# A change to a kernel

A Trainium2 kernel in raw Bass. Each change is traced through the code before it is run; then its result is given, and at the end why.

## The inputs

From the reference program:

~~~python
kernel_name = 'mk_lm_tower_d1_tok_ids768_r4_c03f96'
~~~

The reference program's inputs, by name, type and shape:

~~~text
x: int32 [8, 256]
mask_BS_f1_0: float32 [8, 256]
L0_tok_W3: float32 [64, 5, 3]
L0_tok_W5: float32 [64, 5, 5]
L0_tok_W7: float32 [64, 5, 7]
L0_tok_ln_gamma: float32 [192]
L0_tok_ln_beta: float32 [192]
L0_attn_Wq: float32 [192, 256]
L0_attn_Wk: float32 [192, 256]
L0_attn_Wv: float32 [192, 256]
L0_attn_Wo: float32 [256, 192]
L0_attn_Wg: float32 [192, 192]
L0_ffn_router_w: float32 [192, 8]
L0_ffn_w_gate: float32 [8, 192, 192]
L0_ffn_w_up: float32 [8, 192, 192]
L0_ffn_w_down: float32 [8, 192, 192]
L0_ffn_ws_gate: float32 [192, 768]
L0_ffn_ws_up: float32 [192, 768]
L0_ffn_ws_down: float32 [768, 192]
L0_ffn_sg_w: float32 [192, 1]
L0_ffn_sg_b: float32 [1]
~~~

## The kernel

This version passes the check below. Parts that the changes do not touch are left out, as marked.

~~~python
from contextlib import ExitStack
import concourse.bass as bass
import numpy as np
from concourse import mybir
F32 = mybir.dt.float32
F32R = mybir.dt.float32r
I32 = mybir.dt.int32
U32 = mybir.dt.uint32
ALU = mybir.AluOpType
AX = mybir.AxisListType
ACT = mybir.ActivationFunctionType
AX = mybir.AxisListType
P = 128
B, S, D = 8, 256, 192
TILES = B * S // P
GROUPS = 4
GT = TILES // GROUPS
GN = GT * P
HALF = TILES // 2
# ... lines 20 to 23 left out
EXPERTS, HID = 8, 192
# ... lines 25 to 27 left out
SHARED = 768
WARM = 12
SECOND = (4, 5)
HTILES = SHARED // P
CHUNK = 2 * HID
CHUNKS = EXPERTS + 2 * SHARED // CHUNK
ROUTER = 32
WIN_LO = 64
UROWS = WIN_LO + WIN
def pieces(xt, blocks, cols, tok):
    for a, b in ((0, 0), (0, 1), (1, 0), (2, 2), (2, 3)):
        yield xt[:, a, tok], blocks[:, b, cols]
def tower(nc, windows, classes, conv_w, tok_mask, gamma, beta, w_qk, w_vg, w_o, ident_in, w_gu, w_dn, w_sdn,
          w_router, gate_bias, counting, out):
    ctx = ExitStack()
    with ctx:
# ... lines 44 to 49 left out
        bank = [ctx.enter_context(nc.psum_tensor(f"bank{i}", [P, 512], F32)) for i in range(8)]
        h = sb("h", [P, TILES, D])
        ident = sb("ident", [P, P])
# ... lines 53 to 64 left out
        below, steps = count[:, 0:P], count[:, P:P + TILES]
# ... lines 66 to 88 left out
        xn = sa("xn", [P, GT, D])
        xt = sa("xt", [P, 3, GN], F32R)
# ... lines 91 to 109 left out
        x3 = sb("x3", [P, TILES, D + 1])
        x3t = sb("x3t", [P, 3, B * S], F32R)
        hid = sb("hid", [P, HTILES, GN])
        sg = sb("sg", [P, 2, GN])
        wdn = sb("wdn", [P, EXPERTS, 2, D])
        wsdn = sb("wsdn", [P, HTILES, D])
# ... lines 116 to 166 left out
        s_T = sem("s_T")
        s_hi = sem("s_hi")
        s_lo = sem("s_lo")
# ... lines 170 to 196 left out
        s_T3 = sem("s_T3")
        s_hi3 = sem("s_hi3")
# ... lines 199 to 211 left out
        s_scat = [[sem(f"s_scat{k}{half}") for half in range(2)] for k in range(2)]
# ... lines 213 to 218 left out
        s_hid = sem("s_hid")
        s_sdn = sem("s_sdn")
        s_shr = sem("s_shr")
# ... lines 222 to 233 left out
        s_back = [sem(f"s_back{g}") for g in range(GROUPS)]
# ... lines 235 to 250 left out
        def _(sp):
            sp.dma_start(cls[:, :], classes).then_inc(s_cls, 16)
            sp.dma_start(ids[:, 0, :], windows[:, 0:GN]).then_inc(s_win0, 16)
            sp.dma_start(msk[:, :], tok_mask).then_inc(s_msk, 16)
            sp.dma_start(gam[:, :], gamma).then_inc(s_gb, 16)
            sp.dma_start(bet[:, :], beta).then_inc(s_gb, 16)
            sp.dma_start(ident[:, :], ident_in).then_inc(s_idn, 16)
            sp.dma_start(raw_qk, w_qk).then_inc(s_aw, 16)
            sp.dma_start(raw_vg, w_vg).then_inc(s_aw, 16)
            sp.dma_start(wo[:, :, :], w_o).then_inc(s_idn, 16)
            sp.dma_start(ids[:, 1, :], windows[:, GN:2 * GN]).then_inc(s_win, 16)
            sp.dma_start(count[:, :], counting).then_inc(s_cst, 16)
            sp.dma_start(raw_r[:, :, :], w_router).then_inc(s_cst, 16)
            sp.dma_start(gb[:, :], gate_bias).then_inc(s_cst, 16)
            sp.wait_ge(s_const, 1)
            sp.dma_start(sorted_x.rearrange("(s p) d -> p s d", p=P),
                         zero[:, :].unsqueeze(1).to_broadcast([P, SLOTS, D + 1])).then_inc(s_zx, 16)
            sp.wait_ge(s_wlo, 2)
            for g in range(GROUPS):
                if g in (1, 2):
                    sp.wait_ge(s_oh, g)
                    sp.wait_ge(s_win, 16 * g)
                    sp.dma_start(ids[:, (g + 1) % 2, :], windows[:, (g + 1) * GN:(g + 2) * GN]).then_inc(s_win, 16)
                for j in range(LANES):
                    if g:
                        sp.wait_ge(s_glo, LANES * (g - 1) + j + 1)
                    sp.dma_start(stage[:, j, :, :], w_gu[:, LANES * g + j, :, :]).then_inc(s_wst[j], 16)
            sp.wait_ge(s_pv, 8 * GROUPS)
            sp.dma_start(wsdn[:, :, :], w_sdn).then_inc(s_wsdn, 16)
            sp.dma_start(wdn[:, :, :, :], w_dn).then_inc(s_wdn, 16)
            def load(i, odd):
                for j in range(LANES):
                    sp.dma_start(xs[:, odd, j, :], sorted_x[bass.ds((i * LANES + j) * P, P), :]
                                 ).then_inc(s_xl[odd * LANES + j], 16)
            for k in range(2):
                for half in range(2):
                    sp.wait_ge(s_scat[k][half], 16 * HALF)
            load(0, 0)
            load(1, 1)
            sp.wait_ge(s_kept, 1)
            load(2, 0)
            with sp.Fori(0, (ROUNDS - 3) // 2) as n:
                for k in range(2):
                    sp.wait_ge(s_kept, 2 * n + k + 2)
                    load(2 * n + k + 3, 1 - k)
            for odd in range(2):
                sp.wait_ge(s_st[odd], 16 * LANES * ((ROUNDS + 1 - odd) // 2))
            for g in range(GROUPS):
                for k in range(2):
                    row = 1 + (k * GROUPS + g) * GN
                    sp.dma_start(back[k][:, g * GT:(g + 1) * GT, :],
                                 routed[row:row + GN, :].rearrange("(t p) d -> p t d", p=P)).then_inc(s_back[g], 16)
            for t in range(TILES):
                sp.wait_ge(s_sum[1], t + 1)
                sp.wait_ge(s_shr, t + 1)
                sp.dma_start(out[:, t * D:(t + 1) * D], h[:, t, :]).then_inc(s_out, 16)
            sp.wait_ge(s_out, 16 * TILES)
        @block.gpsimd
        def _(pool):
            pool.memset(zero[:, :], 0.0).then_inc(s_const, 1)
            pool.memset(half_neg[:, :], -0.5).then_inc(s_const, 1)
            pool.memset(qz[:, :, :], 0.0).then_inc(s_const, 1)
            def rsqrt(k, g):
                pool.wait_ge(s_ve[k], g + 1)
                out = rstd[:, k, :] if k < 2 else rstd3[:, bass.ds(g * GT, GT)]
                var = var_eps[:, k, :] if k < 2 else var_eps3[:, bass.ds(g * GT, GT)]
                pool.tensor_tensor(out, var, half_neg[:, :], ALU.pow).then_inc(s_rs[k], 1)
            def affine(g, n):
                wait_apart(pool, s_ev, 8 * g + n + 1)
                diag = sT[:, n % 4, :].rearrange("p (b q) -> p b q", q=P)[:, 0::2, :]
                pool.affine_select(out=diag, in_=diag, compare_op=ALU.is_ge, fill=0.0, base=0,
                                   pattern=[[0, 2], [1, P]], channel_multiplier=-1).then_inc(s_mask, 1)
            def low_chunk(g, j):
                pool.wait_ge(s_ghi, LANES * g + j + 1)
                at = bass.ds((LANES * g + j) * CHUNK, CHUNK)
                pool.tensor_tensor(wgu[:, 1::2, at], stage[:, j, :, :], wgu[:, 0::2, at].bitcast(F32),
                                   ALU.subtract).then_inc(s_glo, 1)
            def attention(g, before, more):
                if before:
# ... lines 330 to 343 left out
                if before and more:
# ... lines 345 to 350 left out
            pool.tensor_tensor(wvg[:, 1::2, :], raw_vg, wvg[:, 0::2, :].bitcast(F32), ALU.subtract).then_inc(s_wlo, 1)
            rsqrt(1, 0)
            attention(0, False, True)
            with pool.Fori(1, GROUPS - 1) as g:
                attention(g, True, True)
            attention(GROUPS - 1, True, False)
            low_chunk(GROUPS - 1, 2)
            rsqrt(2, GROUPS - 1)
            pool.wait_ge(s_zx, 16)
            for k in range(2):
                pool.wait_ge(s_pos, k + 1)
                for t in range(TILES):
                    half = t // HALF
                    if k == 0:
                        pool.wait_ge(s_no, 1)
                    elif t % HALF == 0:
                        pool.wait_ge(s_no, 2 + half)
                    pool.indirect_dma_start(out=sorted_x, out_offset=bass.IndirectOffsetOnAxis(
                        ap=pos[:, k, t:t + 1].bitcast(U32), axis=0), in_=x3[:, t, :], in_offset=None,
                        bounds_check=SLOTS * P - 1, oob_is_err=True).then_inc(s_scat[k][half], 16)
# ... lines 371 to 373 left out
                    wait_apart(pool, s_ys, LANES * i + j + 1)
                    pool.indirect_dma_start(out=routed, out_offset=bass.IndirectOffsetOnAxis(
                        ap=dest[:, odd, j:j + 1].bitcast(U32), axis=0), in_=ys[:, odd, j, :], in_offset=None,
                        bounds_check=2 * (TILES + LANES) * P, oob_is_err=True).then_inc(s_st[odd], 16)
            with pool.Fori(0, ROUNDS // 2) as n:
                for k in range(2):
                    store(2 * n + k, k)
            store(ROUNDS - 1, 0)
        @block.scalar
        def _(act):
            act.dma_start(cw[:, :], conv_w).then_inc(s_cw, 16)
            act.wait_ge(s_const, 1)
            act.activation(rstd3[:, 0:1], zero[:, 0:1], ACT.Exp)
            def embed(g):
                for t in range(GT):
                    if t % 2 == 0:
                        act.wait_ge(s_conv, 2 * g + t // 2 + 1)
# ... lines 391 to 398 stand in the diff
                    act.wait_ge(s_proj, 8 * g + m + 1)
                    wait(act, s_phi, 6 * g + (-2, 0, 1, 3)[m])
                    act.activation(xp1[:, m % 2, :], bank[2 + m % 2][:, :], ACT.Copy, bias=1.0).then_inc(s_act, 1)
                    act.activation(ex[:, m % 2, :], bank[2 + m % 2][:, :], ACT.Exp).then_inc(s_act, 1)
            def values_gates(g):
                for t in range(GT):
                    act.wait_ge(s_proj, 8 * g + 5 + t)
                    b = bank[2 + t % 2]
                    v = vp[:, t, :, :].rearrange("p (a b) c -> p a (b c)", b=2)
                    for odd in range(2):
                        act.activation(v[:, :, 3 * HD * odd:3 * HD * odd + HD],
                                       b[:, 0:256].rearrange("p (a b c) -> p a b c", a=2, b=2)[:, :, odd, :],
# ... lines 411 to 419 stand in the diff
                    act.wait_ge(s_sc, 8 * g + n + 1)
                    if n >= 4:
                        act.wait_ge(s_pv, 8 * g + n - 3)
                    act.activation(sT[:, n % 4, :], bank[4 + n % 2][:, 0:384], ACT.Copy).then_inc(s_ev, 1)
                    if n >= 3 and n % 2:
                        numerators(g, n // 2 - 1)
                    if n == 6 and more:
                        high(g + 1)
                    if n == 3 and not more:
                        high3(0)
                    if n in (1, 3, 5) and more or n == 1:
                        high_chunk(g, n // 2 if more else 2)
                    if n == 6 and not more:
                        high3(1)
                numerators(g, 3)
                if not more:
                    high3(2)
# ... lines 437 to 460 left out
            with act.Fori(1, GROUPS - 1) as g:
# ... lines 462 to 465 left out
            attention(GROUPS - 1, False)
# ... lines 467 to 471 left out
            def shared(g, first, behind):
                for m in range(first, behind):
                    act.wait_ge(s_sgu, HTILES * g + m + 1)
                    wait(act, s_hid, HTILES * g + m - 1)
# ... lines 476 to 481 left out
            high3(GROUPS - 1)
            shared(0, 4, 5)
            logits(GROUPS - 1)
# ... lines 485 to 487 left out
            shared(0, 5, HTILES)
            shared(1, 0, HTILES)
            shared(2, 0, HTILES)
# ... lines 491 to 502 left out
            def round_(i, odd, before, more):
# ... lines 504 to 508 left out
                if before:
# ... lines 510 to 521 left out
            shared(3, 0, HTILES)
        @block.vector
        def _(dve):
# ... lines 525 to 535 left out
                dve.wait_ge(s_mv[k], g * GT + GT)
                dve.tensor_scalar(var_eps[:, k, :] if k < 2 else var_eps3[:, bass.ds(g * GT, GT)], mv[:, k, :, 1], eps, None, ALU.add).then_inc(s_ve[k], 1)
                if k == 2:
                    dve.tensor_copy(mean3[:, bass.ds(g * GT, GT)], mv[:, k, :, 0]).then_inc(s_mean, 1)
            def embedding_norm(g, n):
                dve.wait_ge(s_rs[0], g + 1)
                for t in range(GT):
                    dve.scalar_tensor_tensor(out=emb[:, t, :], in0=emb[:, t, :], scalar=mv[:, 0, t, 0:1],
                                             in1=gam[:, :], op0=ALU.subtract, op1=ALU.mult).then_inc(s_gam, 1)
                for t in range(GT):
                    dve.wait_ge(s_gam, GT * g + t + 1)
                    dve.scalar_tensor_tensor(out=tile_of(h, g, t)[:, 0, :], in0=emb[:, t, :],
                                             scalar=rstd[:, 0, t:t + 1],
                                             in1=bet[:, :], op0=ALU.mult, op1=ALU.add).then_inc(s_h0, 1)
                wait_apart(dve, s_h0, GT * g + GT)
            def normed(g):
                dve.wait_ge(s_rs[1], g + 1)
                for t in range(GT):
# ... lines 554 to 561 stand in the diff
                for m in (2 * pair, 2 * pair + 1):
                    dve.wait_ge(s_act, 8 * g + 2 * m + 2)
                    parts = [(kphi[:, pair, :], slice(0, P))] if m % 2 == 0 else \
                        [(qz[0:HD, 2 * pair, :], slice(0, HD)), (qz[HD:P, 2 * pair + 1, :], slice(HD, P))]
                    for dst, r in parts:
                        dve.scalar_tensor_tensor(out=dst, in0=ex[r, m % 2, :], scalar=1.0, in1=xp1[r, m % 2, :],
                                                 op0=ALU.min, op1=ALU.max).then_inc(s_phi, 1)
            def reciprocals(g):
                dve.wait_ge(s_denT, g + 1)
                for odd in range(2):
                    dve.tensor_scalar(den[:, :, odd::2, 0],
                                      bank[4 + odd][:, 384:384 + 2 * GT].rearrange("p (t c) -> p t c", t=GT),
                                      1e-6, None, ALU.max).then_inc(s_den, 1)
                dve.wait_ge(s_den, 2 * g + 2)
                dve.reciprocal(rec[:, :, :, 0], den[:, :, :, 0]).then_inc(s_rec, 1)
                dve.wait_ge(s_rec, g + 1)
                dve.tensor_copy(recB[:, :, :, :], rec[:, :, :, :].to_broadcast([P, GT, HEADS, HD])).then_inc(s_recB, 1)
            def divide(g):
# ... lines 580 to 585 left out
            def gated(g):
                for t in range(GT):
                    dve.wait_ge(s_wo, 2 * g + t // 2 + 1)
                    b = bank[2 + t // 2]
                    gg = gate_of(g, t)[:, 0, :]
                    dve.scalar_tensor_tensor(out=gg, in0=gg, scalar=1.0,
                                             in1=b[:, (t % 2) * D:(t % 2 + 1) * D], op0=ALU.add,
                                             op1=ALU.mult).then_inc(s_wog, 1)
            def residual(g):
                for t in range(GT):
                    hh = tile_of(h, g, t)
                    dve.wait_ge(s_wog, 4 * g + t + 1)
                    dve.scalar_tensor_tensor(out=hh, in0=gate_of(g, t), scalar=0.5, in1=hh, op0=ALU.mult,
                                             op1=ALU.add).then_inc(s_res, 1)
            def normed3(g):
                dve.wait_ge(s_mean, g + 1)
                dve.wait_ge(s_rs[2], g + 1)
                for t in range(GT * g, GT * g + GT):
# ... lines 604 to 613 stand in the diff
                dve.wait_ge(s_lg, g + 1)
                dve.tensor_copy(lg[:, g * GT:(g + 1) * GT, :],
                                bank[7][:, 0:GT * ROUTER].rearrange("p (t c) -> p t c", t=GT)[:, :, 0:EXPERTS + 1]
                                ).then_inc(s_lgv, 1)
            def shared_hidden(g, m):
                dve.wait_ge(s_sg, HTILES * g + m + 1)
                dve.tensor_tensor(hid[:, m, :], bank[3 + 2 * (m % 2)][:, :], sg[:, m % 2, :],
                                  ALU.mult).then_inc(s_hid, 1)
            def attention(g, before, more):
                if more:
                    dve.wait_ge(s_win, 16 * g + 16)
                    make_onehot(g + 1)
                features(g, 0)
                if before:
                    reciprocals(g - 1)
                features(g, 1)
                if before:
                    divide(g - 1)
# ... lines 632 to 637 left out
                if before:
# ... lines 639 to 643 left out
                if before:
# ... lines 645 to 647 left out
                if before:
# ... lines 649 to 653 left out
            dve.tensor_tensor(cwr[WIN_LO:UROWS, :], cw[WIN_LO:UROWS, :], cwr[WIN_LO:UROWS, :].bitcast(F32),
                              ALU.subtract).then_inc(s_cwr, 1)
# ... lines 656 to 658 left out
            statistics(0, 0, lambda t: emb[:, t, :], 1e-12, s_emb)
            dve.wait_ge(s_gb, 32)
            embedding_norm(0, 0)
            statistics(1, 0, lambda t: tile_of(h, 0, t)[:, 0, :], 1e-5)
            dve.wait_ge(s_whi, 1)
            dve.tensor_tensor(wqk[:, 1::2, :], raw_qk[:, :, :], wqk[:, 0::2, :].bitcast(F32),
                              ALU.subtract).then_inc(s_wlo, 1)
            normed(0)
            low(0)
            dve.wait_ge(s_const, 5)
            attention(0, False, True)
            with dve.Fori(1, GROUPS - 1) as g:
                attention(g, True, True)
            dve.wait_ge(s_cst, 48)
            dve.tensor_copy(x3[:, :, D], token_no).then_inc(s_no, 1)
            dve.wait_ge(s_wr, 2)
            dve.tensor_tensor(wr[:, 1::2, :], raw_r[:, :, :], wr[:, 0::2, :].bitcast(F32), ALU.subtract).then_inc(s_wr, 1)
            attention(GROUPS - 1, True, False)
# ... lines 677 to 684 stand in the diff
            gated(GROUPS - 1)
            residual(GROUPS - 1)
            logits(1)
            dve.wait_ge(s_res, GT * GROUPS)
            statistics(2, GROUPS - 1, lambda t: tile_of(h, GROUPS - 1, t)[:, 0, :], 1e-5)
            shared_hidden(0, 1)
            dve.memset(run[:, :, :, :], 0.0).then_inc(s_clear, 1)
            dve.memset(ends[:, :, :], 0.0).then_inc(s_clear, 1)
            normed3(GROUPS - 1)
            shared_hidden(0, 2)
            logits(2)
            shared_hidden(0, 3)
            low3(GROUPS - 1)
            logits(GROUPS - 1)
            chain = [0]
            def step(ins):
                chain[0] += 1
                ins.then_inc(s_r, 1)
                dve.wait_ge(s_r, chain[0])
            all3 = [P, TILES, EXPERTS]
            def choose(k):
# ... lines 706 to 709 left out
                if k == 0:
                    shared_hidden(0, HTILES - 1)
                step(dve.tensor_tensor(pick[:, k, :, :], tmp[:, :, :], tmp2[:, :, 0:1].to_broadcast(all3), ALU.is_equal))
            dve.wait_ge(s_lgv, GROUPS)
            step(dve.tensor_reduce(best[:, 0, :, 0], lg[:, :, 0:EXPERTS], AX.X, ALU.max))
            dve.tensor_tensor(tmp[:, :, :], lg[:, :, 0:EXPERTS], best[:, 0, :, :].to_broadcast(all3),
                              ALU.subtract).then_inc(s_diff, 1)
# ... lines 717 to 735 left out
            step(dve.tensor_tensor(wide[:, :, :], total.unsqueeze(2).to_broadcast(wide3),
                                   steps.unsqueeze(1).to_broadcast(wide3), ALU.is_gt))
# ... lines 738 to 744 left out
            step(dve.tensor_tensor(tmp[:, :, :], bank[0][:, 0:P].rearrange("p (t e) -> p t e", t=TILES), tmp[:, :, :],
                                   ALU.add))
            for k in range(2):
                step(dve.tensor_tensor(tmp2[:, :, :], tmp[:, :, :], pick[:, k, :, :], ALU.mult))
                step(dve.tensor_reduce(pos_f[:, k, :], tmp2[:, :, :], AX.X, ALU.add))
                dve.tensor_copy(pos[:, k, :], pos_f[:, k, :]).then_inc(s_pos, 1)
            dve.wait_ge(s_sdn, 2)
            shared_hidden(1, 0)
            slot3 = [1, SLOTS, EXPERTS]
            step(dve.tensor_tensor(at_slot[:, :, :], slot_no[0:1, :].unsqueeze(2).to_broadcast(slot3),
                                   ends[0:1, 1, 4:].unsqueeze(1).to_broadcast(slot3), ALU.is_ge))
            step(dve.tensor_reduce(expert_f[:, :, 0], at_slot[:, :, :], AX.X, ALU.add))
            dve.tensor_scalar(expert[:, :], expert_f[:, :, 0], float(EXPERTS - 1), None, ALU.min).then_inc(s_eid, 1)
            shared_hidden(1, 1)
            step(dve.tensor_scalar(alpha[:, 0, :], one[:, :, 0], 0.5, 0.5, ALU.mult, ALU.add))
            step(dve.tensor_scalar(alpha[:, 1, :], alpha[:, 0, :], -1.0, 1.0, ALU.mult, ALU.add))
            step(dve.tensor_tensor(tmp2[:, :, 1], best[:, 0, :, 0], best[:, 1, :, 0], ALU.add))
            step(dve.reciprocal(tmp2[:, :, 2], tmp2[:, :, 1]))
# ... lines 763 to 772 stand in the diff
                                             op1=ALU.add).then_inc(s_shr, 1)
            def second_rows(half):
                dve.wait_ge(s_scat[0][half], 16 * HALF)
                no = x3[:, half * HALF:(half + 1) * HALF, D]
                dve.tensor_scalar(no, no, float(TILES * P), None, ALU.add).then_inc(s_no, 1)
# ... lines 778 to 787 stand in the diff
                dve.wait_ge(s_xhi, 2 * i + 2)
                dve.scalar_tensor_tensor(out=pad[:, :], in0=xs[:, odd, :, D], scalar=0.0,
                                         in1=spare[:, odd * LANES:(odd + 1) * LANES], op0=ALU.is_equal,
                                         op1=ALU.mult).then_inc(s_pad, 1)
                dve.tensor_tensor(xst[:, 1, :], bank[0][:, 0:LANES * P], xst[:, 0, :].bitcast(F32),
                                  ALU.subtract).then_inc(s_xlo, 1)
                dve.tensor_tensor(xst[D1:P, 2, :], bank[1][0:D1, 0:LANES * P], xst[0:D1, 2, :].bitcast(F32),
                                  ALU.subtract).then_inc(s_xlo, 1)
                dve.wait_ge(s_pad, i + 1)
                dve.tensor_tensor(dest_f[:, odd, :], pad[:, :], xs[:, odd, :, D], ALU.add).then_inc(s_kept, 1)
            def round_(i, more, odd, before):
                for j in range(LANES):
                    dve.wait_ge(s_si, LANES * i + j + 1)
                    dve.tensor_tensor(hs[:, j, :], bank[2 + j][:, HID:2 * HID], sgs[:, j, :],
                                      ALU.mult).then_inc(s_hs, 1)
                dve.wait_ge(s_kept, i + 1)
                if not isinstance(before, int) or before:
                    dve.wait_ge(s_st[odd], 16 * LANES * before)
# ... lines 806 to 814 stand in the diff
                    round_(2 * n + k, True, k, n)
            round_(ROUNDS - 1, False, 0, ROUNDS // 2)
            def add_routed(tiles):
                for k in range(2):
                    for t in tiles:
                        if k == 0:
                            dve.wait_ge(s_back[t // GT], 32)
                        else:
                            dve.wait_ge(s_sum[0], t + 1)
                        dve.scalar_tensor_tensor(out=h[:, t, :], in0=back[k][:, t, :], scalar=gates[:, k, t:t + 1],
                                                 in1=h[:, t, :], op0=ALU.mult, op1=ALU.add).then_inc(s_sum[k], 1)
            for m in range(HTILES):
                shared_hidden(3, m)
                if m in (3, 4):
                    add_routed(range(2 * m - 6, 2 * m - 4))
# ... lines 830 to 836 stand in the diff
                pe.wait_ge(s_oh, g + 1)
                wait(pe, s_lo, 2 * g)
                for t in range(GT):
                    mm = pe.matmul(bank[t // 2][:, (t % 2) * D:(t % 2 + 1) * D], onehot[:, t * P:(t + 1) * P],
                                   cwr[:, :], start=True, stop=True)
                    if t % 2:
                        mm.then_inc(s_conv, 1)
# ... lines 844 to 850 stand in the diff
            def scores(g, n):
                hd, b = n // 2, n % 2
                if n >= 2:
                    pe.wait_ge(s_ev, 8 * g + n - 1)
                if n % 4 == 0:
                    pe.wait_ge(s_phi, 6 * g + (3 if n == 0 else 6))
                for kt in range(2):
                    o = b * S + kt * P
                    mm = pe.matmul(bank[4 + n % 2][:, kt * S:kt * S + S - kt * P], kphi[:, hd // 2, o:o + P],
                                   qz[:, hd, o:b * S + S], start=True, stop=True)
                mm.then_inc(s_sc, 1)
            def weighted(g, n):
                hd, b = n // 2, n % 2
                if b == 0:
                    wait(pe, s_nd, 4 * g + hd - 1)
                pe.wait_ge(s_mask, 8 * g + n + 1)
                for kt in range(2):
                    mm = pe.matmul(bank[6 + hd % 2][:, b * S + kt * P:b * S + S], vp[:, 2 * b + kt, hd, :],
                                   sT[:, n % 4, kt * S:kt * S + S - kt * P], start=kt == 0, stop=kt == 1)
                mm.then_inc(s_pv, 1)
            def denominators(g):
                for hd in range(HEADS):
                    wait_apart(pe, s_nd, 4 * g + hd + 1)
                    r = HD if hd % 2 == 0 else 0
                    for t in range(GT):
                        c = 384 + 2 * t + hd // 2
                        mm = pe.transpose(bank[4 + hd % 2][:, c:c + 1], numden[r:r + 1, hd, t * P:(t + 1) * P],
                                          ident[r:r + 1, r:r + 1])
                mm.then_inc(s_denT, 1)
            def spread(g):
                pe.wait_ge(s_recB, g + 1)
                for pair in range(2):
                    for t in range(GT):
                        mm = pe.transpose(bank[4 + pair][:, t * P:(t + 1) * P],
                                          recB[:, t, 2 * pair:2 * pair + 2, :].rearrange("p h c -> p (h c)"), ident[:, :])
                    mm.then_inc(s_recT, 1)
            def keys_queries(g, pair):
                if pair == 0:
                    pe.wait_ge(s_hi, 2 * g + 1)
                for m in (2 * pair, 2 * pair + 1):
# ... lines 891 to 894 left out
                    for k, (x, w) in enumerate(pieces(xt, wqk, slice(m * P, (m + 1) * P), slice(0, GN))):
                        if m == 0 and k in (2, 3):
                            pe.wait_ge(s_lo, 2 * g + k - 1)
                        mm = pe.matmul(bank[2 + m % 2][:, :], w, x, start=k == 0, stop=k == 4)
                    mm.then_inc(s_proj, 1)
            def values_gates(g):
                for t in range(GT):
                    if t < 2:
                        pe.wait_ge(s_act, 8 * g + 6 + 2 * t)
                    else:
                        pe.wait_ge(s_vg, 12 * g + 3 * t - 3)
                    for k, (x, w) in enumerate(pieces(xt, wvg, slice(0, 448), slice(t * P, (t + 1) * P))):
                        mm = pe.matmul(bank[2 + t % 2][:, 0:448], x, w, start=k == 0, stop=k == 4)
                    mm.then_inc(s_proj, 1)
            def output(g, last):
                pe.wait_ge(s_nrm, 4 * g + 4)
                for t in range(GT):
                    if t % 2 == 0 and not last:
                        pe.wait_ge(s_vg, 12 * (g + 1) + (9, 12)[t // 2])
                    for k in range(2):
                        mm = pe.matmul(bank[2 + t // 2][:, (t % 2) * D:(t % 2 + 1) * D], oT[:, k, t * P:(t + 1) * P],
                                       wo[:, k, :], start=k == 0, stop=k == 1)
                    if t % 2:
                        mm.then_inc(s_wo, 1)
            def transposes3(g):
# ... lines 920 to 926 stand in the diff
            def router(g):
                pe.wait_ge(s_lo3, 2 * g + 2)
                wait(pe, s_lgc, g)
                for k, (x, w) in enumerate(pieces(x3t, wr, slice(0, ROUTER), slice(g * GN, (g + 1) * GN))):
                    mm = pe.matmul(bank[6][0:ROUTER, :], w, x, start=k == 0, stop=k == 4)
                mm.then_inc(s_lgT, 1)
            def logits(g):
                pe.wait_ge(s_lgc, g + 1)
                wait(pe, s_lgv, g)
                for t in range(GT):
                    mm = pe.transpose(bank[7][:, t * ROUTER:(t + 1) * ROUTER], lgT[:, g % 2, t * P:(t + 1) * P],
                                      ident[0:ROUTER, 0:ROUTER])
                mm.then_inc(s_lg, 1)
            def counts():
                pe.wait_ge(s_taken, 1)
                m = taken[:, :, :].rearrange("p t e -> p (t e)")
                pe.matmul(bank[0][:, 0:P], below, m, start=True, stop=True)
                pe.matmul(bank[0][:, P:2 * P], ones[:, :], m, start=True, stop=True).then_inc(s_cnt, 1)
            def shared_up(g, m):
                if not isinstance(g, int) or g or m >= 2:
                    pe.wait_ge(s_hid, HTILES * g + m - 1)
                for k in range(2):
                    c = EXPERTS * CHUNK + k * SHARED + m * P
# ... lines 950 to 962 stand in the diff
                    elif n == 0:
                        pe.wait_ge(s_hid, HTILES * g + HTILES - 1)
                    mm = pe.matmul(bank[6 + t // 2][:, (t % 2) * D:(t % 2 + 1) * D], hid[:, m, t * P:(t + 1) * P],
                                   wsdn[:, m, :], start=m == 0, stop=m == HTILES - 1)
                mm.then_inc(s_sdn, 1)
            def attention(g, before, more):
                keys_queries(g, 0)
                if before:
                    denominators(g - 1)
                keys_queries(g, 1)
                if more:
                    embed(g + 1)
                if before:
                    spread(g - 1)
                values_gates(g)
                if before:
                    output(g - 1, False)
# ... lines 980 to 996 left out
            pe.wait_ge(s_idn, 32)
            transposes(0)
            pe.wait_ge(s_wlo, 2)
            pe.wait_ge(s_const, 5)
            attention(0, False, True)
            with pe.Fori(1, GROUPS - 1) as g:
                attention(g, True, True)
            attention(GROUPS - 1, True, False)
            def experts_of(i, rounds):
                n = rounds * LANES
                _, es = nc.values_load_multi_w_load_instructions(
                    expert[0:1, bass.ds(LANES * i, n)], engines=(mybir.EngineType.PE,), min_val=0, max_val=EXPERTS - 1,
                    skip_runtime_bounds_check_because="VectorE limits it to EXPERTS - 1, and a count is not negative")
                return [es[k:k + LANES] for k in range(0, n, LANES)]
            transposes3(2)
            pe.wait_ge(s_wr, 3)
            pe.wait_ge(s_nd, HEADS * GROUPS - 1)
# ... lines 1014 to 1022 stand in the diff
            output(GROUPS - 1, True)
            logits(1)
            shared_up(0, 1)
            pe.wait_ge(s_wog, TILES)
            shared_up(0, 2)
            logits(2)
            shared_up(0, 3)
            transposes3(GROUPS - 1)
            shared_up(0, 4)
            router(GROUPS - 1)
            logits(GROUPS - 1)
# ... lines 1034 to 1050 stand in the diff
            def rows(i, odd, pair):
                for j in range(LANES):
                    pe.wait_ge(s_xl[odd * LANES + j], 16 * pair + 16)
                for j in range(LANES):
                    pe.transpose(bank[0][:, j * P:(j + 1) * P], xs[:, odd, j, 0:P], ident[:, :])
                for j in range(LANES):
                    mm = pe.transpose(bank[1][0:D1, j * P:(j + 1) * P], xs[:, odd, j, P:D], ident[:, :])
                mm.then_inc(s_xT, 1)
            def up(i, j, e):
                if j == 0:
                    pe.wait_ge(s_xlo, 2 * i + 2)
                if not isinstance(i, int) or i:
                    if j == 2:
                        pe.wait_ge(s_ys, LANES * (i - 1))
                for n, (x, w) in enumerate(pieces(xst, wgu, bass.ds(e * CHUNK, CHUNK), slice(j * P, (j + 1) * P))):
                    mm = pe.matmul(bank[2 + j][:, 0:CHUNK], x, w, start=n == 0, stop=n == 4)
                mm.then_inc(s_gu, 1)
            def turn(i):
                for j in range(LANES):
                    pe.wait_ge(s_hs, LANES * i + j + 1)
                    pe.transpose(bank[5][:, j * P:(j + 1) * P], hs[:, j, 0:P], ident[:, :])
                    mm = pe.transpose(bank[6][0:HID - P, j * P:(j + 1) * P], hs[:, j, P:HID], ident[:, :])
                mm.then_inc(s_hT, 1)
            def down(i, more, es):
                for j in range(LANES):
                    if j == 0:
                        pe.wait_ge(s_hTc, 2 * i + 2)
                    if j == 2 and more:
                        pe.wait_ge(s_hs, LANES * (i + 1) + 3)
                    for k, r in ((0, P), (1, HID - P)):
                        mm = pe.matmul(down_bank(j), hsT[0:r, k, j * P:(j + 1) * P],
                                       wdn[0:r, bass.ds(es[j], 1), k, :].rearrange("p a d -> p (a d)"), start=k == 0, stop=k == 1)
                    mm.then_inc(s_dn, 1)
            def round_(i, es, before, more, odd, pair):
                up(i, 0, es[0])
                up(i, 1, es[1])
# ... lines 1087 to 1097 stand in the diff
                round_(2 * n + 1, e1, e0, True, 0, n + 1)
                round_(2 * n + 2, e2, e1, True, 1, n + 1)
            e0, e1, e2 = experts_of(ROUNDS - 3, 3)
            round_(ROUNDS - 2, e1, e0, True, 0, (ROUNDS - 1) // 2)
            round_(ROUNDS - 1, e2, e1, False, 0, 0)
            down(ROUNDS - 1, False, e2)
            for m in range(HTILES):
# ... lines 1105 to 1112 stand in the diff
    padded = np.full((B, S + 2 * half), -1, x.dtype)
    padded[:, half:half + S] = x
    windows = np.stack([padded[:, k:k + S].reshape(-1) for k in range(TAPS) for _ in range(CLS)])
    conv = np.zeros((TAPS, CLS, D), W3.dtype)
    for n, w in enumerate((W3, W5, W7)):
        k = w.shape[2]
        conv[half - k // 2:half + k // 2 + 1, :, 64 * n:64 * n + 64] = w.transpose(2, 1, 0)
    classes = np.zeros((P, 1), np.float32)
    for lo in (0, WIN_LO):
        classes[lo:lo + WIN, 0] = np.tile(np.arange(CLS), TAPS)
    def doubled(w, pad):
        return np.concatenate([w, np.full((WIN_LO - WIN, w.shape[1]), pad, w.dtype), w])
    def twice(w):
        return np.ascontiguousarray(np.stack([w[:P], np.concatenate([w[P:], w[P:]])], axis=1))
    qk = np.concatenate([Wk[:, :P], Wq[:, :P], Wk[:, P:], Wq[:, P:]], axis=1)
    vg = np.concatenate([Wv, Wg], axis=1)
    gu = np.concatenate([w_gate, w_up], axis=2).transpose(1, 0, 2).reshape(D, EXPERTS * CHUNK)
    gu = np.concatenate([gu, ws_gate, ws_up], axis=1)
# ... lines 1131 to 1141 left out
    return {
# ... lines 1143 to 1150 left out
        "w_dn": dn, "w_sdn": np.ascontiguousarray(ws_down.reshape(HTILES, P, D).transpose(1, 0, 2)),
# ... lines 1152 to 1170 left out
~~~

## The check

Each version is built for the chip and then run in the instruction-level simulator with its race detector on. The run must end, and the outputs must be finite and agree with the reference within bounds. A version can fail by a data race, a semaphore race, a deadlock, NaN or inf, wrong values, a read of memory that it has not written, or a refusal by the build. The simulator fills memory that was never written with NaN and refuses most reads of bytes that still belong to an earlier tile.

## Change 1, to the kernel above

~~~diff
--- before.py
+++ after.py
@@ -391,8 +391,9 @@
                     act.activation(emb[:, t, :], bank[t // 2][:, (t % 2) * D:(t % 2 + 1) * D], ACT.Copy,
                                    scale=msk[:, bass.ds(g * GT + t, 1)]).then_inc(s_emb, 1)
             def high(g):
-                act.wait_ge(s_T, g + 1)
+                act.wait_ge(s_T, 2 * g + 1)
                 act.activation(xt[:, 0, :], bank[0][:, :], ACT.Copy).then_inc(s_hi, 1)
+                act.wait_ge(s_T, 2 * g + 2)
                 act.activation(xt[0:D1, 2, :], bank[1][0:D1, :], ACT.Copy).then_inc(s_hi, 1)
             def feature_parts(g):
                 for m in range(4):
@@ -411,9 +412,10 @@
                                        ACT.Copy).then_inc(s_vg, 1)
                     act.activation(gate_of(g, t)[:, 0, :], b[:, 256:448], ACT.Tanh, scale=0.5).then_inc(s_vg, 1)
             def high3(g):
-                act.wait_ge(s_T3, g + 1)
+                act.wait_ge(s_T3, 2 * g + 1)
                 tok = slice(g * GN, (g + 1) * GN)
                 act.activation(x3t[:, 0, tok], bank[0][:, :], ACT.Copy).then_inc(s_hi3, 1)
+                act.wait_ge(s_T3, 2 * g + 2)
                 act.activation(x3t[0:D1, 2, tok], bank[1][0:D1, :], ACT.Copy).then_inc(s_hi3, 1)
             def heads(g, more):
                 for n in range(8):
@@ -554,8 +556,9 @@
                     dve.tensor_scalar(xn[:, t, :], tile_of(h, g, t)[:, 0, :], mv[:, 1, t, 0:1], rstd[:, 1, t:t + 1],
                                       ALU.subtract, ALU.mult).then_inc(s_xn, 1)
             def low(g):
+                dve.wait_ge(s_hi, 2 * g + 1)
+                dve.tensor_tensor(xt[:, 1, :], bank[0][:, :], xt[:, 0, :].bitcast(F32), ALU.subtract).then_inc(s_lo, 1)
                 dve.wait_ge(s_hi, 2 * g + 2)
-                dve.tensor_tensor(xt[:, 1, :], bank[0][:, :], xt[:, 0, :].bitcast(F32), ALU.subtract).then_inc(s_lo, 1)
                 dve.tensor_tensor(xt[D1:P, 2, :], bank[1][0:D1, :], xt[0:D1, 2, :].bitcast(F32),
                                   ALU.subtract).then_inc(s_lo, 1)
             def features(g, pair):
@@ -604,10 +607,11 @@
                     dve.tensor_scalar(x3[:, t, 0:D], h[:, t, :], mean3[:, t:t + 1], rstd3[:, t:t + 1], ALU.subtract,
                                       ALU.mult).then_inc(s_x3, 1)
             def low3(g):
-                dve.wait_ge(s_hi3, 2 * g + 2)
+                dve.wait_ge(s_hi3, 2 * g + 1)
                 tok = slice(g * GN, (g + 1) * GN)
                 dve.tensor_tensor(x3t[:, 1, tok], bank[0][:, :], x3t[:, 0, tok].bitcast(F32),
                                   ALU.subtract).then_inc(s_lo3, 1)
+                dve.wait_ge(s_hi3, 2 * g + 2)
                 dve.tensor_tensor(x3t[D1:P, 2, tok], bank[1][0:D1, :], x3t[0:D1, 2, tok].bitcast(F32),
                                   ALU.subtract).then_inc(s_lo3, 1)
             def logits(g):
@@ -677,8 +681,8 @@
             low3(0)
             normed3(2)
             low3(1)
+            reciprocals(GROUPS - 1)
             low3(2)
-            reciprocals(GROUPS - 1)
             divide(GROUPS - 1)
             shared_hidden(0, 0)
             logits(0)
@@ -763,10 +767,9 @@
             step(dve.tensor_tensor(tmp2[:, :, 3], tmp2[:, :, 2], alpha[:, 1, :], ALU.mult))
             for k in range(2):
                 step(dve.tensor_tensor(gates[:, k, :], best[:, k, :, 0], tmp2[:, :, 3], ALU.mult))
-            def add_shared(g):
-                for t in range(GT):
-                    if t % 2 == 0:
-                        dve.wait_ge(s_sdn, 2 * g + (t // 2 + 1 if g == GROUPS - 1 else 2))
+            def add_shared(g, tiles, products):
+                dve.wait_ge(s_sdn, products)
+                for t in tiles:
                     n = GT * g + t
                     dve.scalar_tensor_tensor(out=h[:, n, :], in0=bank[6 + t // 2][:, (t % 2) * D:(t % 2 + 1) * D],
                                              scalar=alpha[:, 0, n:n + 1], in1=h[:, n, :], op0=ALU.mult,
@@ -778,10 +781,10 @@
             for m in range(2, HTILES):
                 shared_hidden(1, m)
                 if m == 2:
-                    add_shared(0)
+                    add_shared(0, range(GT), 2)
                 if m in SECOND:
                     second_rows(SECOND.index(m))
-            add_shared(1)
+            add_shared(1, range(GT), 4)
             for m in range(HTILES):
                 shared_hidden(2, m)
             def low_rows(i, odd):
@@ -806,9 +809,11 @@
                 dve.tensor_copy(dest[:, odd, :], dest_f[:, odd, :]).then_inc(s_dest, 1)
                 if more:
                     low_rows(i + 1, 1 - odd)
+            add_shared(2, (0, 2), 5)
             low_rows(0, 0)
-            add_shared(2)
+            add_shared(2, (1,), 6)
             round_(0, True, 0, 0)
+            add_shared(2, (3,), 7)
             round_(1, True, 1, 0)
             with dve.Fori(1, ROUNDS // 2) as n:
                 for k in range(2):
@@ -830,7 +835,8 @@
             for g in range(1, GROUPS):
                 add_routed(range(g * GT, (g + 1) * GT))
             dve.wait_ge(s_sum[1], TILES)
-            add_shared(3)
+            add_shared(3, (0, 1), 8)
+            add_shared(3, (2, 3), 9)
         @block.tensor
         def _(pe):
             def embed(g):
@@ -844,7 +850,8 @@
             def transposes(g):
                 pe.wait_ge(s_xn, GT * g + GT)
                 for t in range(GT):
-                    pe.transpose(bank[0][:, t * P:(t + 1) * P], xn[:, t, 0:P], ident[:, :])
+                    mm = pe.transpose(bank[0][:, t * P:(t + 1) * P], xn[:, t, 0:P], ident[:, :])
+                mm.then_inc(s_T, 1)
                 for t in range(GT):
                     mm = pe.transpose(bank[1][0:D1, t * P:(t + 1) * P], xn[:, t, P:D], ident[:, :])
                 mm.then_inc(s_T, 1)
@@ -920,7 +927,8 @@
                 pe.wait_ge(s_x3, GT * g + GT)
                 wait(pe, s_lo3, 2 * g)
                 for t in range(GT):
-                    pe.transpose(bank[0][:, t * P:(t + 1) * P], x3[:, g * GT + t, 0:P], ident[:, :])
+                    mm = pe.transpose(bank[0][:, t * P:(t + 1) * P], x3[:, g * GT + t, 0:P], ident[:, :])
+                mm.then_inc(s_T3, 1)
                 for t in range(GT):
                     mm = pe.transpose(bank[1][0:D1, t * P:(t + 1) * P], x3[:, g * GT + t, P:D], ident[:, :])
                 mm.then_inc(s_T3, 1)
@@ -950,13 +958,12 @@
                     for n, (x, w) in enumerate(pieces(x3t, wgu, slice(c, c + P), bass.ds(g * GN, GN))):
                         mm = pe.matmul(bank[2 + 2 * (m % 2) + k][:, :], w, x, start=n == 0, stop=n == 4)
                 mm.then_inc(s_sgu, 1)
-            def shared_down(g, half):
-                if half == 0:
+            def shared_down(g, tiles):
+                if 0 in tiles:
                     wait(pe, s_shr, GT * g)
-                last = g == GROUPS - 1
-                pair = (2 * half, 2 * half + 1) if last else (half, half + 2)
-                steps = [(t, m) for t in pair for m in range(HTILES)] if last else \
-                    [(t, m) for ms in (range(HTILES - 1), (HTILES - 1,)) for t in pair for m in ms]
+                together = tiles[0] // 2 != tiles[-1] // 2
+                steps = [(t, m) for ms in (range(HTILES - 1), (HTILES - 1,)) for t in tiles for m in ms] \
+                    if together else [(t, m) for t in tiles for m in range(HTILES)]
                 for n, (t, m) in enumerate(steps):
                     if m == HTILES - 1:
                         pe.wait_ge(s_hid, HTILES * g + HTILES)
@@ -1014,9 +1021,9 @@
             router(0)
             denominators(GROUPS - 1)
             router(1)
+            spread(GROUPS - 1)
             pe.wait_ge(s_glo, CHUNKS)
             shared_up(0, 0)
-            spread(GROUPS - 1)
             logits(0)
             router(2)
             pe.wait_ge(s_hid, 1)
@@ -1034,17 +1041,17 @@
             shared_up(0, 5)
             pe.wait_ge(s_lgv, GROUPS)
             pe.wait_ge(s_wsdn, 16)
-            shared_down(0, 0)
+            shared_down(0, (0, 2))
             counts()
             shared_up(1, 0)
-            shared_down(0, 1)
+            shared_down(0, (1, 3))
             for m in range(1, HTILES):
                 shared_up(1, m)
-            shared_down(1, 0)
-            shared_down(1, 1)
+            shared_down(1, (0, 2))
+            shared_down(1, (1, 3))
             for m in range(HTILES):
                 shared_up(2, m)
-            shared_down(2, 0)
+            shared_down(2, (0, 2))
             pe.wait_ge(s_eid, 1)
             first, = experts_of(0, 1)
             pe.wait_ge(s_wdn, 16)
@@ -1087,11 +1094,14 @@
                 if more:
                     rows(i + 1, odd, pair)
                 up(i, 2, es[2])
+                if not before:
+                    pe.wait_ge(s_shr, 2 * GT + 3)
+                    shared_down(2, (3,))
                 if before:
                     down(i - 1, True, before)
                 turn(i)
             rows(0, 0, 0)
-            shared_down(2, 1)
+            shared_down(2, (1,))
             round_(0, first, None, True, 1, 0)
             with pe.Fori(0, (ROUNDS - 3) // 2) as n:
                 e0, e1, e2 = experts_of(2 * n, 3)
@@ -1105,8 +1115,8 @@
                 if m == 1:
                     pe.wait_ge(s_ys, SLOTS)
                 shared_up(3, m)
-            shared_down(3, 0)
-            shared_down(3, 1)
+            shared_down(3, (0, 1))
+            shared_down(3, (2, 3))
 def lay_out(x, mask, W3, W5, W7, gamma, beta, Wq, Wk, Wv, Wo, Wg, router_w, w_gate, w_up, w_down, ws_gate,
             ws_up, ws_down, sg_w, sg_b):
     half = TAPS // 2
~~~

### Trace

1. The hunks in diff order.
- ACT `high`/`high3`: one wait becomes two (s_T, s_T3 at 2g+1 and 2g+2). Banks 0 and 1, xt, x3t.
- DVE `low`/`low3`: first subtract waits s_hi / s_hi3 at 2g+1, second at 2g+2.
- DVE: `reciprocals(3)` moves before `low3(2)`. Banks 4, 5; den, rec, recB.
- `add_shared(g, tiles, products)`: a single s_sdn wait, then the listed tiles. Banks 6, 7; h; s_shr.
- Call sites: (0, all, 2), (1, all, 4), (2, (0,2), 5), (2, (1,), 6), (2, (3,), 7), (3, (0,1), 8), (3, (2,3), 9).
- PE `transposes`/`transposes3`: an extra increment after bank 0.
- PE `shared_down(g, tiles)`: the s_shr wait occurs only if 0 is in tiles.
- PE: `spread(3)` moves before the s_glo wait and `shared_up(0, 0)`.
- PE: group 2's second half is split into (1,) after `rows(0, 0, 0)` and (3,) inside round 0, behind `pe.wait_ge(s_shr, 2 * GT + 3)`.

2. Counts on s_T. g=0: bank 0 gives 1, bank 1 gives 2, and `high(0)` waits 1 and 2. g=1: 3 and 4. g=3: 7 and 8. All increments come from TensorE, whose matmuls complete in program order (the Trainium skill's TensorE page). s_T3 behaves alike. While ACT reads bank 0, PE writes bank 1, a different bank. Counts agree.

3. Does `low` now read too early? `dve.wait_ge(s_hi, 2 * g + 1)` follows the ACT copy of xt[:, 0] from bank 0. DVE then reads bank 0 while ACT reads bank 1. The second subtract waits 2g+2, after ACT has read bank 1. PE `keys_queries` uses xt[:, 0] for k=0,1 behind s_hi 2g+1, xt[:, 1] for k=2 behind s_lo 2g+1, and xt[:, 2] for k=3 behind s_lo 2g+2. Each piece has its producer. `embed` still waits s_lo 2g before reusing banks 0 and 1, and `transposes3` waits s_lo3 2g. Closed by those lines.

4. Can the move of `reciprocals(3)` deadlock? PE order: transposes3(2), router(0), denominators(3), router(1), spread(3). transposes3(2) needs s_lo3 4 and s_x3 12, both from DVE work before `reciprocals(3)`. router(0) needs s_lo3 2. denominators(3) needs ACT's last numerators. Then s_denT 4 frees DVE, which gives s_recB 4 for `spread`. No edge leads back. `low3(2)` needs s_hi3 6, produced by ACT after transposes3(2). No cycle.

5. Does the earlier `spread` overwrite live data? It fills banks 4 and 5. The denominators there are read by `reciprocals`, and s_recB 4 comes after those reads. The score evacuations precede ACT's last numerators, awaited by `denominators`. `shared_up(0, 0)` uses banks 2 and 3. `shared_up(0, 1)`, on banks 4 and 5, still follows `output`, which waits s_nrm 16. Closed.

6. Counts on s_sdn, one increment per `shared_down`: (0,(0,2))=1, (0,(1,3))=2, group 1 = 3 and 4, (2,(0,2))=5, (2,(1,))=6, (2,(3,))=7, group 3 = 8 and 9. The DVE thresholds match. s_shr: 4, 8, then tiles 0 and 2 give 9 and 10, tile 1 gives 11, tile 3 gives 12, and the last group reaches 16. SP waits `s_shr >= t + 1`; group 2's order differs from t, but SP also waits s_sum[1] t+1, whose increment comes from DVE instructions after every group 2 addition. Group 3 is in order.

7. Round 0 on PE: up, up, rows, up, wait s_shr 11, tile 3. s_shr 11 needs DVE `add_shared(2, (1,), 6)`, which needs s_sdn 6 from tile 1's products, issued before round 0. No deadlock. That wait also puts tile 2's bank 7 read before tile 3's bank 7 write.

8. Does tile 1 have such a wait? Its output is `bank[6 + t // 2][:, (t % 2) * D:...]`: bank 6, columns 192 to 383. DVE's `add_shared(2, (0, 2), 5)` reads bank 6, columns 0 to 191, for tile 0, as soon as s_sdn is 5. In the old code DVE waited s_sdn 2*2+2 = 6 before any group 2 read, so all writes to banks 6 and 7 were finished.

9. PE's path from s_sdn=5 to tile 1: `wait_ge(s_eid, 1)`, `experts_of(0, 1)`, `wait_ge(s_wdn, 16)`, `rows(0, 0, 0)` with s_xl at 16, then `shared_down(2, (1,))`. Inside it, `if 0 in tiles` is false, so s_shr is not awaited. The m loop gives n=0 a wait on s_hid 17 and m=5 a wait on s_hid 18.

10. Could one of these imply the tile 0 read? s_hid 18 comes from `shared_hidden(2, 5)`, ahead of `add_shared(2, (0, 2), 5)` on DVE. s_eid is earlier still. s_xl comes from SP loads after s_scat, whose second pass depends on s_no from `second_rows`, during group 1. s_wdn depends on s_pv. None comes from DVE at or after the tile 0 read; its first effect is s_shr 9, which PE does not await before tile 1. The read of bank 6 and the write of bank 6 are unordered.

11. Do disjoint columns excuse it? Both use 128 partitions, so all quadrants. The Trainium skill's PSUM page states that a TensorE write with a VectorE read in one bank and quadrant is a collision even at disjoint columns, and requires guarding by bank. The s_xl stall may separate the two in time, but orders nothing.

12. A further place: `add_shared(2, (3,), 7)` reads bank 7 after DVE's round 0, while PE goes on to `down(0)` through `down_bank(j)`. That definition is left out, so nothing is concluded. `turn(0)` on bank 6 waits s_hs, after tile 1's read. Group 3's (0,1) and (2,3) use separate banks 6 and 7.

13. Weighing: values, counts and progress hold. The outstanding fault is the bank 6 pair, DVE reading tile 0 against PE writing tile 1, with no semaphore between them. The forecast is a data race in the form of a PSUM bank conflict. The remaining doubt is whether the x-row loads hold PE back far enough for a time-based detector to see no overlap.

Verdict before the run: it fails with a data race (chance of passing: 22 in 100).

### Result

The version failed with a data race.

~~~text
PsumBankConflict: PSUM bank conflict (core 0): DVE READ(bank6) and the earlier PE WRITE(bank6) both use PSUM bank 6, partitions 0-31, and nothing orders them: the earlier instruction is PE instruction #798 and engine DVE is only synchronized with PE instructions through #786.
Prior Instruction I-3083 :  PE Matmult wait:S[s_hid]>=18 out=[dt.float32@bank6_set+192:[[512, 128], [1, 192]]] in=[dt.float32@wsdn_set+960:[[1152, 128], [1, 192]], dt.float32@hid_set+2688:[[3072, 128], [1, 128]]] start_tensor_calc=False stop_tensor_calc=True tile_size=(128, 128) tile_position=(0, 0)  update:S[s_sdn]++1
Current Instruction I-1903 : DVE TensorScalarPtr wait:S[s_sdn]>=5 out=[dt.float32@h_set+1536:[[3072, 128], [1, 192]]] in=[dt.float32@bank6_set:[[512, 128], [1, 192]], dt.float32@alpha_set+8:[[32, 128], [1, 1]], dt.float32@h_set+1536:[[3072, 128], [1, 192]]] op0=AluOpType.mult reverse0=False op1=AluOpType.add reverse1=False apply_transpose=False is_tensor_scalar_addr=False is_scalar_tensor_tensor=True is_tensor_tensor_scan=False negate_second_output=False  update:S[s_shr]++1
~~~

## Trying a fix

Step 10 found it: offset bank6_set+192 at s_hid 18 is tile 1's write; h_set+1536, at s_sdn 5, is tile 0's read. PE needs s_shr 9. Step 12's slip is likely alike: down(0) may write bank 7 before tile 3's read, so PE needs s_shr 12 too.

~~~diff
--- before.py
+++ after.py
@@ -1102,6 +1102,8 @@
                 turn(i)
             rows(0, 0, 0)
+            pe.wait_ge(s_shr, 2 * GT + 1)
             shared_down(2, (1,))
             round_(0, first, None, True, 1, 0)
+            pe.wait_ge(s_shr, 2 * GT + 4)
             with pe.Fori(0, (ROUNDS - 3) // 2) as n:
                 e0, e1, e2 = experts_of(2 * n, 3)
~~~

s_shr 9 puts tile 0's read before tile 1's write and needs only s_sdn 5, already issued. s_shr 12 orders tile 3's read before down(0). It follows low_rows(1), whose s_xlo 4 the next up(1, 0) awaits anyway, and s_sdn 7 is already issued, so neither wait should close a cycle. The left-out definition of down_bank and the scalar engine's left-out lines remain the risk. Chance of passing: 88 in 100.

The patched version passed the check.

The pass confirms that the wait for `s_shr` 9 cures the reported race: tile 1's products no longer overlap tile 0's addition. The patched version was not run on a chip. The wait for 12 guesses at the left-out `down_bank`; no run tested it alone, so it is unproven. Placed ahead of the loop, it also holds back `up(1, 0)` until tile 3's addition, giving up that overlap. The split into (0, 2), (1,) and (3,) stays.

## Why change 1 failed

The rule is in the Trainium skill's PSUM page: accesses of two engines to one bank and quadrant must be ordered. The page measured the collision even at disjoint columns and found that colliding reads mostly return wrong data, so a chip is at risk whenever the accesses overlap in time.

Before the change, DVE waited `s_sdn` for 2*2+2 = 6 ahead of any group 2 read, so all four tiles were already written.

The trace in hindsight. The forecast was right, by the true cause. Steps 8 to 10 decided it, and hold: the old threshold of 6 against the new 5, and the finding that no PE wait before tile 1 depends on DVE work at or after the tile 0 read. Step 11 applied the bank rule despite disjoint columns.

The result settles step 13's doubt: the `s_xl` stall did not hide the pair from the detector. Step 12 rested on the left-out `down_bank` and rightly drew nothing from it. The failing run reported bank 6 alone, and the patched version has a wait for bank 7 as well, so neither run shows whether that place was a fault.

To carry over. When a consumer's semaphore threshold is lowered so that it may start after part of the products, check whether any later write of the producer shares a PSUM bank and quadrant with the consumer's reads, disjoint columns included, and whether some chain of waits puts that write after those reads.
